# A change to a kernel

A Trainium2 kernel in Tile for eight cores. Each change is traced through the code before it is run; then its result is given, and at the end why.

## The inputs

From the reference program:

~~~python
kernel_name = 'mk_xattn_ffn_d1_seqx_r8_af38a8'
~~~

The reference program's inputs, by name, type and shape, before any split over the cores:

~~~text
x: bfloat16 [16, 256, 128]
ctx_1024: bfloat16 [16, 1601, 128]
L0_xattn_q_w: bfloat16 [128, 128]
L0_xattn_q_b: bfloat16 [128]
L0_xattn_k_w: bfloat16 [128, 128]
L0_xattn_k_b: bfloat16 [128]
L0_xattn_v_w: bfloat16 [128, 128]
L0_xattn_v_b: bfloat16 [128]
L0_xattn_o_w: bfloat16 [128, 128]
L0_xattn_o_b: bfloat16 [128]
L0_ffn_router_w: bfloat16 [8, 128]
L0_ffn_w1: bfloat16 [8, 128, 512]
L0_ffn_w2: bfloat16 [8, 512, 128]
~~~

## The kernel

This version passes the check below. Lines that stand in the diff are not repeated here, as marked.

~~~python
import ml_dtypes
import numpy as np
from concourse import bass, mybir
from concourse.libnrt import CoreAddress, get_dma_mask_from_physical, logical_to_physical_core_id
F32 = mybir.dt.float32
BF = mybir.dt.bfloat16
I32 = mybir.dt.int32
AF = mybir.ActivationFunctionType
ALU = mybir.AluOpType
AX = mybir.AxisListType
ET = mybir.EngineType
NEG = -30000.0
SCALE = 8.0 ** -0.5
CAP = 1281.0
SAFE = 160.0
BIG = 3.0e38
def input_shard_spec():
    ax = ("core_a", "core_b", "hbm")
    return {"x": (ax, None, None), "ctx_1024": (ax, None, None)}
def _pack(cols):
    off, parts, n = {}, [], 0
    for k, a in cols.items():
        off[k] = (n, a.shape[1])
        n += a.shape[1]
        parts.append(a)
    return np.concatenate(parts, 1).astype(ml_dtypes.bfloat16), off
def _consts():
    p = np.arange(128)
    A, B = {}, {}
    pos = np.arange(256, dtype=np.float32)
    freq = 1.0 / 10000.0 ** (np.arange(4, dtype=np.float32) / 4)
    ang = pos[None, :] * freq[(p % 4)][:, None]
    sign = np.where(p % 8 < 4, -1.0, 1.0)[:, None]
    A["cos"] = np.cos(ang)
    A["sin"] = np.sin(ang) * sign
    A["hm"] = np.repeat((np.arange(4)[None, :] == ((p // 8) % 4)[:, None]).astype(float), 64, axis=1)
    A["hb"] = (np.arange(16)[None, :] == (p // 8)[:, None]).astype(float)
    m = np.zeros((128, 2, 2, 128))
    j = np.arange(128)
    for v in range(2):
        for hf in range(2):
            i = (32 * hf + p % 32)[:, None]
            ok = ((j < 64) & (j >= i) & (v == 0)) | ((j >= 64) & (j - 64 <= i))
            m[:, v, hf] = np.where(ok, 0.0, NEG)
    B["mask"] = m.reshape(128, 512)
    B["irep"] = (np.arange(32)[None, :] == (p % 32)[:, None]).astype(float)
    B["triu"] = (p[:, None] < p[None, :]).astype(float)
    B["ones"] = np.ones((128, 128))
    e = np.zeros((4, 32))
    for hh in range(4):
        e[hh, 8 * hh : 8 * hh + 8] = 1.0
    B["eo"] = np.broadcast_to(e.reshape(1, 128), (128, 128))
    mq = np.zeros((128, 2, 128))
    i = (p % 64)[:, None]
    for v in range(2):
        ok = ((j < 64) & (j >= i) & (v == 0)) | ((j >= 64) & (j - 64 <= i))
        mq[:, v] = np.where(ok, 0.0, NEG)
    B["mq"] = mq.reshape(128, 256)
    return _pack(A), _pack(B)
def kernel(tc, ins, outs):
    nc = tc.nc
    x, ctx = ins["x"], ins["ctx_1024"]
    out = outs[0]
    (caA, offA), (caB, offB) = _consts()
    tabA = nc.inline_tensor(caA, name="tabA")
    tabB = nc.inline_tensor(caB, name="tabB")
    rmask = np.zeros((8, 64), np.float32)
    for r in range(8):
        for q in range(8):
            rmask[r, q * 8 : q * 8 + 8] = 1.0 if q < r else 0.0
    rtab = nc.inline_tensor(rmask, name="rtab")
# ... lines 72 to 98 stand in the diff
        nc.scalar.dma_start(out=wn[:, 0, :], in_=ins["L0_xattn_q_w"][:, :])
        nc.sync.dma_start(out=cA[:], in_=tabA[:, :])
        nc.sync.dma_start(out=wn[:, 2, :], in_=ins["L0_xattn_v_w"][:, :])
# ... lines 102 to 146 stand in the diff
        xn = sb.tile([128, 4, 128], BF, name="xn")
        st = sb.tile([128, 4, 6], F32, name="st")
        mv = sb.tile([128, 4, 2], F32, name="mv")
        rs = sb.tile([128, 4], F32, name="rs")
        qr = sb.tile([128, 2, 256], BF, name="qr")
        qx = sb.tile([128, 2, 4, 4, 64], BF, name="qx")
        sq = sb.tile([128, 2, 2, 256], BF, name="sq")
        ra = sb.tile([128, 2, 2, 2, 256], BF, name="ra")
# ... lines 155 to 233 stand in the diff
            cp(
                vx[:, b].rearrange("k t g x -> k (t g) x").rearrange("k a (h x) -> k a h x", x=40)[:, :, :, 0:8],
                pv[:].rearrange("k t g h d -> k (t g) h d"),
            )
        maskv = C("mask").rearrange("p (v f k) -> p v f k", v=2, f=2)
# ... lines 239 to 287 stand in the diff
                            start=True,
                            stop=True,
                        )
# ... lines 291 to 310 stand in the diff
                flag[0:1, b : b + 1], engines=[ET.PE, ET.DVE, ET.Pool], min_val=0, max_val=128
            )[1]
            with tc.If(rv < 128, preferred_fallthrough_block=False):
                true_max(b)
# ... lines 315 to 353 stand in the diff
        st2 = sb.tile([128, 4, 6], F32, name="st2")
# ... lines 355 to 363 stand in the diff
        M = sb.tile([128, 4, 8], BF, name="M")
        sh = sb.tile([128, 4], F32, name="sh")
# ... lines 366 to 637 stand in the diff
        finv = fin[:].rearrange("p i d -> p (i d)")
        def region(piece, t, r):
            if piece == "b0":
                return (t[:, r, 0], finv[:, 0:256])
            if piece == "b1j0":
                return (t[:, r, 1, 0:128], finv[:, 256:384])
            return (t[:, r, 1, 128:256], finv[:, 384:512])
        with tc.collective(replica_groups=groups, shared_outs=[alls[:]], sems=4) as cc:
            for stage in ((0,), (1,), (2, 3)):
                for arm in tc.SwitchCoreId([ET.Pool], n=128):
                    lg0 = arm.logical - arm.logical % 8
                    rank = arm.logical % 8
                    t_phys = logical_to_physical_core_id(lg0)
                    if rank == 0:
                        if stage[0] == 0:
                            cc.wait_entry_barrier(synchronizes=[])
                        for k in stage:
                            piece, rr = pieces[k]
                            tot = 0
                            for r in range(rr.start, rr.stop):
                                m = get_dma_mask_from_physical(logical_to_physical_core_id(lg0 + r), t_phys)
                                tot += bin(m).count("1")
                            cc.wait_inc(cc.sems[k], tot, acquire=[region(piece, alls, rr)[0]])
                    else:
                        t = CoreAddress.from_physical(t_phys)
                        for k in stage:
                            piece, rr = pieces[k]
                            if rr.start <= rank < rr.stop:
                                dst, src = region(piece, alls, rank)
                                cc.remote_dma(
                                    dst,
                                    src,
                                    remote_sem=cc.sems[k],
                                    pid=t.pnc,
                                    routing_id=t.rid,
                                    dma_engine_mask=get_dma_mask_from_physical(arm.pa.phys, t_phys),
                                )
        ov = out.rearrange("(r b) (p j) d -> b p r (j d)", b=2, j=2)
        nc.sync.dma_start(out=ov[0, :, 1:8], in_=alls[:, 1:8, 0])
        for b in range(2):
            nc.scalar.dma_start(
                out=out[b].rearrange("(p j) d -> p j d", j=2), in_=fin[:, 2 * b : 2 * b + 2, :]
            )
        nc.sync.dma_start(out=ov[1, :, 1:4], in_=alls[:, 1:4, 1])
        nc.sync.dma_start(out=ov[1, :, 4:8], in_=alls[:, 4:8, 1])
~~~

## The check

Each version is built for the chip and then run in the instruction-level simulator with its race detector on. The run must end, and the outputs must be finite and agree with the reference within bounds. A version can fail by a data race, a semaphore race, a deadlock, NaN or inf, wrong values, a read of memory that it has not written, or a refusal by the build. The simulator fills memory that was never written with NaN and refuses most reads of bytes that still belong to an earlier tile. Tile gives a tile its slot at its first write; tiles of one tag take their slots in the order in which the code first writes them, while other ready work may be reordered; a deadlock over slots is found when the kernel is built. The race detector takes semaphore waits and drains, with what follows from them, as order. Queue order serves between TensorE's matmuls and transposes, except in the row-tile case below; on another engine it does not order a compute instruction's write after an earlier compute instruction's read, whatever the distance. It also counts as data races, when nothing orders them, two engines on one PSUM bank and 32-partition quadrant, reads included; two matmuls from different row tiles of one tiling mode into one bank and quadrant; and two Pool instructions in which different Q7 cores both read or both write the same 16 partitions, the cores being counted from each operand's start partition. A wait on an engine's compute instruction covers its earlier compute instructions. Most reads of SBUF or PSUM bytes last written under another tensor's name are refused, padding included.

## Change 1, to the kernel above

~~~diff
--- before.py
+++ after.py
@@ -72,27 +72,32 @@
     groups = [list(range(8))]
     with (
         tc.sbuf_pool(name="sb", bufs=1) as sb,
-        tc.psum_pool(name="pbig", bufs=3) as pbig,
+        tc.psum_pool(name="pbig", bufs=1) as pbig,
         tc.psum_pool(name="psm", bufs=2) as psm,
+        tc.manual_schedule(engines={ET.PE, ET.Activation, ET.DVE, ET.Pool}),
     ):
+        V, P_, T = nc.vector, nc.gpsimd, nc.tensor
         nc.scalar.preload_act_table_set("natural_log_exp_and_others")
         xt = sb.tile([128, 2, 2, 128], BF, name="xt")
         ct = sb.tile([128, 2, 2, 128], BF, name="ct")
         cA = sb.tile([128, caA.shape[1]], BF, name="cA")
         cB = sb.tile([128, caB.shape[1]], BF, name="cB")
         wn = sb.tile([128, 4, 128], BF, name="wn")
-        bcol = sb.tile([128, 4], BF, name="bcol")
-        obr = sb.tile([1, 128], BF, name="obr")
         rwn = sb.tile([8, 128], BF, name="rwn")
         w1 = sb.tile([128, 8, 512], BF, name="w1")
         w2 = sb.tile([128, 8, 4, 128], BF, name="w2")
         rm = sb.tile([1, 8, 8], F32, name="rm")
+        brow = sb.tile([1, 4, 2, 128], BF, name="brow")
         def C(k):
             if k in offA:
                 a, n = offA[k]
                 return cA[:, a : a + n]
             a, n = offB[k]
             return cB[:, a : a + n]
+        def big(tag, shape, name):
+            return pbig.tile(shape, F32, name=name, tag=tag)
+        def sm(shape, name, dt=F32):
+            return psm.tile(shape, dt, name=name, tag="sm")
         nc.sync.dma_start(out=xt[:], in_=x.rearrange("b (p j) d -> p b j d", j=2))
         nc.scalar.dma_start(out=ct[:], in_=ctx[:, 0:256, :].rearrange("b (p j) d -> p b j d", j=2))
         nc.sync.dma_start(out=wn[:, 1, :], in_=ins["L0_xattn_k_w"][:, :])
@@ -102,45 +107,60 @@
         nc.sync.dma_start(out=cB[:], in_=tabB[:, :])
         nc.sync.dma_start(out=wn[:, 3, :], in_=ins["L0_xattn_o_w"][:, :])
         w1d, w2d = ins["L0_ffn_w1"], ins["L0_ffn_w2"]
-        pid = nc.sync.partition_id()
-        nc.sync.dma_start(out=rm[:].rearrange("o a b -> o (a b)"), in_=rtab[bass.ds(pid, 1), :])
         for q in range(2):
             nc.sync.dma_start(out=w1[:, 4 * q : 4 * q + 4, :], in_=w1d[4 * q : 4 * q + 4].rearrange("e h f -> h e f"))
         for q in range(2):
             nc.sync.dma_start(
                 out=w2[:, 4 * q : 4 * q + 4], in_=w2d[4 * q : 4 * q + 4].rearrange("e (p c) h -> p e c h", c=4)
             )
-        ident = sb.tile([128, 128], BF, name="ident")[:]
+        pid = nc.sync.partition_id()
+        nc.sync.dma_start(out=rm[:].rearrange("o a b -> o (a b)"), in_=rtab[bass.ds(pid, 1), :])
+        idp = sb.tile([128, 256], BF, name="idp")
+        ident = idp[:, 0:128]
+        wz = sb.tile([128, 512], BF, name="wz")
         vx = sb.tile([128, 2, 4, 4, 160], BF, name="vx")
         ctxT = sb.tile([128, 2, 320], BF, name="ctxT")
         kT = sb.tile([128, 2, 320], BF, name="kT")
         epsc = sb.tile([128, 1], F32, name="epsc")
         alls = sb.tile([128, 8, 2, 256], BF, name="alls")
-        mhalf = sb.tile([128, 2], F32, name="mhalf")
         lgp = sb.tile([128, 4, 16], F32, name="lgp")
         rep = sb.tile([128, 4, 8], F32, name="rep")
         onef = sb.tile([1, 128], F32, name="onef")
-        vbb = sb.tile([128, 128], BF, name="vbb")
-        brow = sb.tile([1, 2, 2, 128], BF, name="brow")
         onr = sb.tile([1, 256], BF, name="onr")
-        for i, k in ((1, "k"), (0, "q")):
-            nc.gpsimd.dma_start(out=brow[:, i, 0, :], in_=ins[f"L0_xattn_{k}_b"].rearrange("(o d) -> o d", o=1))
-        def bias_load(i):
-            k = "kqvo"[i]
-            nc.gpsimd.dma_start(out=bcol[:, i : i + 1], in_=ins[f"L0_xattn_{k}_b"].rearrange("(p o) -> p o", o=1))
-        nc.gpsimd.memset(ident, 0.0)
-        nc.gpsimd.affine_select(
+        mhalf = sb.tile([128, 2], F32, name="mhalf")
+        ebase = sb.tile([128, 2, 128], F32, name="ebase")
+        U32 = mybir.dt.uint32
+        V.memset(wz[:].bitcast(U32), 0)
+        V.memset(idp[:].bitcast(U32), 0)
+        def row_load(k, i):
+            P_.dma_start(out=brow[:, i, 0, :], in_=ins[f"L0_xattn_{k}_b"].rearrange("(o d) -> o d", o=1))
+        row_load("k", 1)
+        row_load("q", 0)
+        P_.affine_select(
             out=ident, in_=ident, compare_op=ALU.not_equal, fill=1.0, base=0, pattern=[[-1, 128]], channel_multiplier=1
         )
-        bias_load(2)
-        bias_load(3)
-        nc.gpsimd.dma_start(out=obr[:], in_=ins["L0_xattn_o_b"].rearrange("(o d) -> o d", o=1))
-        nc.gpsimd.dma_start(out=rwn[:], in_=ins["L0_ffn_router_w"][:, :])
-        nc.vector.memset(onr[:], 1.0)
-        nc.vector.memset(ctxT[:, :, 0:64], 0.0)
-        nc.vector.memset(kT[:, :, 0:64], 0.0)
-        nc.vector.memset(epsc[:], 1e-5)
-        nc.vector.memset(vx[:, 0].rearrange("p b c d -> p (b c d)").bitcast(mybir.dt.uint32), 0)
+        P_.affine_select(
+            out=idp[:, 128:256].rearrange("p (a h e) -> p a h e", h=2, e=4),
+            in_=idp[:, 128:256].rearrange("p (a h e) -> p a h e", h=2, e=4),
+            compare_op=ALU.not_equal,
+            fill=1.0,
+            base=-4,
+            pattern=[[-8, 16], [4, 2], [-1, 4]],
+            channel_multiplier=1,
+        )
+        row_load("v", 2)
+        row_load("o", 3)
+        P_.dma_start(out=rwn[:], in_=ins["L0_ffn_router_w"][:, :])
+        P_.memset(ebase[:], float(np.exp(SCALE)))
+        V.memset(epsc[:], 1e-5)
+        V.memset(onr[:], 1.0)
+        V.memset(ctxT[:, :, 0:64], 0.0)
+        V.memset(kT[:, :, 0:64], 0.0)
+        V.memset(vx[:, 0].rearrange("p b c d -> p (b c d)").bitcast(U32), 0)
+        V.memset(lgp[:], BIG)
+        V.memset(rep[:], BIG)
+        V.memset(onef[:], 1.0)
+        V.memset(mhalf[:], -0.5)
         wT = sb.tile([128, 2, 256], BF, name="wT")
         wvo = sb.tile([128, 2, 128], BF, name="wvo")
         xnT = sb.tile([128, 2, 256], BF, name="xnT")
@@ -155,79 +175,104 @@
         ke = sb.tile([128, 2, 256], BF, name="ke")
         hmv = C("hm").rearrange("p (h q) -> p h q", h=4)
         csv = cA[:, 0:512].rearrange("p (v s) -> p v s", v=2)
-        def ctx_T(b):
-            pc = psm.tile([128, 2, 128], BF, name=f"pc{b}", tag="sm")
+        wps = big("C", [128, 2, 512], "wps")
+        def warm(dst, n=1):
+            for _ in range(n):
+                T.matmul(dst, wz[:, 0:128], wz[:], start=True, stop=True, skip_group_check=True)
+        def tiles(b):
+            return (2 * b, 2 * b + 1)
+        def bsl(b):
+            return slice(2 * b, 2 * b + 2)
+        def ctx_T(b, cp):
+            pc = sm([128, 2, 128], f"pc{b}", BF)
             for j in range(2):
-                nc.tensor.transpose(pc[:, j, :], ct[:, b, j, :], ident)
-            nc.scalar.copy(ctxT[:, b, 64:320].rearrange("d (p j) -> d j p", j=2), pc[:])
-        def ln1_stats(b):
-            for i in (2 * b, 2 * b + 1):
-                nc.vector.bn_stats(st[:, i, :], xt[:, b, i % 2, :])
-            for i in (2 * b, 2 * b + 1):
-                nc.vector.bn_aggr(mv[:, i, :], st[:, i, :])
+                T.transpose(pc[:, j, :], ct[:, b, j, :], ident)
+            cp(ctxT[:, b, 64:320].rearrange("d (p j) -> d j p", j=2), pc[:])
+        def ln1_bn(b):
+            for i in tiles(b):
+                V.bn_stats(st[:, i, :], xt[:, b, i % 2, :])
+        def ln1_aggr(b):
+            for i in tiles(b):
+                V.bn_aggr(mv[:, i, :], st[:, i, :])
         def ln1_rs(b):
-            bs = slice(2 * b, 2 * b + 2)
-            nc.scalar.activation(rs[:, bs], mv[:, bs, 1], AF.Ln, bias=epsc[:], scale=1.0)
-            nc.scalar.activation(rs[:, bs], rs[:, bs], AF.Exp, scale=-0.5)
+            nc.scalar.activation(rs[:, bsl(b)], mv[:, bsl(b), 1], AF.Ln, bias=epsc[:], scale=1.0)
+            nc.scalar.activation(rs[:, bsl(b)], rs[:, bsl(b)], AF.Exp, scale=-0.5)
         def ln1_apply(b, eng):
-            for i in (2 * b, 2 * b + 1):
+            for i in tiles(b):
                 eng.tensor_scalar(
                     xn[:, i, :], xt[:, b, i % 2, :], mv[:, i, 0:1], rs[:, i : i + 1], ALU.subtract, ALU.mult
                 )
-        def x_T(b):
-            px = psm.tile([128, 2, 128], BF, name=f"px{b}", tag="sm")
+        def x_T(b, cp):
+            px = sm([128, 2, 128], f"px{b}", BF)
             for j in range(2):
-                nc.tensor.transpose(px[:, j, :], xn[:, 2 * b + j, :], ident)
-            nc.scalar.copy(xnT[:, b, :].rearrange("d (p j) -> d j p", j=2), px[:])
-        def bias_mm(pq, i):
-            for v in range(2):
-                nc.tensor.matmul(
-                    pq[:, v, :], brow[:, i, v, :], onr[:], start=(v == 0), stop=False, skip_group_check=True
-                )
+                T.transpose(px[:, j, :], xn[:, 2 * b + j, :], ident)
+            cp(xnT[:, b, :].rearrange("d (p j) -> d j p", j=2), px[:])
         def proj(pq, i, rhs):
             for v in range(2):
-                nc.tensor.matmul(
-                    pq[:, v, :], wT[:, i, 128 * v : 128 * v + 128], rhs, start=False, stop=True, skip_group_check=True
+                T.matmul(
+                    pq[:, v, :],
+                    wT[:, i, 128 * v : 128 * v + 128],
+                    rhs,
+                    start=(v == 0),
+                    stop=False,
+                    skip_group_check=True,
                 )
+            for v in range(2):
+                T.matmul(pq[:, v, :], brow[:, i, v, :], onr[:], start=False, stop=True, skip_group_check=True)
         def rope(eng, src, i, b, dst, cs):
             eng.tensor_tensor(ra[:, i, b, :, cs], src[:, :, cs], csv[:, :, cs], ALU.mult)
             eng.tensor_tensor(dst, ra[:, i, b, 0, cs], ra[:, i, b, 1, cs], ALU.add)
         def expand_q(b, t0, t1):
             n = t1 - t0
             src = qr[:, b, 64 * t0 : 64 * t1].rearrange("p (t q) -> p t q", q=64)
-            nc.vector.tensor_tensor(
+            V.tensor_tensor(
                 qx[:, b, t0:t1],
                 src.unsqueeze(2).to_broadcast([128, n, 4, 64]),
                 hmv.unsqueeze(1).to_broadcast([128, n, 4, 64]),
                 ALU.mult,
             )
         flag = sb.tile([1, 2], I32, name="flag")
-        def check_mm(b):
-            pn = psm.tile([128, 512], F32, name=f"pn{b}", tag="sm")
+        pns, oks = {}, {}
+        def squares(b):
+            V.tensor_tensor(sq[:, 0, b], kT[:, b, 64:320], kT[:, b, 64:320], ALU.mult)
+            V.tensor_tensor(sq[:, 1, b], qr[:, b], qr[:, b], ALU.mult)
+        def check_a(b):
+            pn = pns[b] = sm([128, 512], f"pn{b}")
             for i in range(2):
                 for j in range(2):
-                    nc.tensor.matmul(
+                    T.matmul(
                         pn[:, 16 * (2 * i + j) : 16 * (2 * i + j) + 16],
                         sq[:, i, b, 128 * j : 128 * j + 128],
                         C("hb"),
                         start=True,
                         stop=True,
                     )
+        def check_b(b):
             mx = sb.tile([128, 1], F32, name=f"mx{b}")
-            ok = sb.tile([128, 1], BF, name=f"ok{b}")
-            nc.vector.tensor_reduce(mx[:], pn[:, 0:64], axis=AX.X, op=ALU.max)
-            nc.vector.tensor_scalar(ok[:], mx[:], SAFE, None, ALU.is_le)
-            nc.tensor.matmul(pn[0:1, 256:257], ok[:], C("ones")[:, 0:1], start=True, stop=True)
-            nc.vector.tensor_copy(flag[:, b : b + 1], pn[0:1, 256:257])
+            ok = oks[b] = sb.tile([128, 1], BF, name=f"ok{b}")
+            V.tensor_reduce(mx[:], pns[b][:, 0:64], axis=AX.X, op=ALU.max)
+            V.tensor_scalar(ok[:], mx[:], SAFE, None, ALU.is_le)
+        def check_c(b):
+            T.matmul(pns[b][0:1, 256:257], oks[b][:], C("ones")[:, 0:1], start=True, stop=True)
+            V.tensor_copy(flag[:, b : b + 1], pns[b][0:1, 256:257])
         def v_mm(b):
-            pv = psm.tile([128, 4, 4, 4, 8], F32, name=f"pv{b}", tag="sm")
+            pv = sm([128, 4, 4, 4, 8], f"pv{b}")
+            T.matmul(
+                pv[:].rearrange("k t g h d -> k t (g h d)"),
+                onr[:, 0:128],
+                brow[:, 2, 0, :].unsqueeze(1).to_broadcast([1, 4, 128]),
+                start=True,
+                stop=False,
+                skip_group_check=True,
+            )
             for t in range(4):
-                nc.tensor.matmul(
+                T.matmul(
                     pv[:, t].rearrange("k g h d -> k (g h d)"),
                     ctxT[:, b, 64 * t : 64 * t + 128],
                     wvo[:, 0, :],
-                    start=True,
+                    start=False,
                     stop=True,
+                    skip_group_check=True,
                 )
             return pv
         def v_evac(b, pv, cp):
@@ -239,49 +284,52 @@
         mqv = C("mq").rearrange("p (v k) -> p v k", v=2)
         irep, eo = C("irep"), C("eo")
         Pt, Sd = {}, {}
-        def scores(b, tp):
-            S = [pbig.tile([128, 2, 2, 4, 64], F32, name=f"S{b}{tp}{gp}", tag="big") for gp in range(2)]
-            for ti in range(2):
-                t = 2 * tp + ti
-                for g in range(4):
-                    r = slice(32 * g, 32 * g + 32)
-                    nc.tensor.matmul(
-                        S[g // 2][:, g % 2, ti],
-                        kT[r, b, 64 * t : 64 * t + 128],
-                        qx[r, b, t],
-                        start=(ti == 0),
-                        stop=False,
-                        skip_group_check=True,
-                    )
+        def mask_mm(b, tp, gp):
+            S = Sd[b, tp, gp] = big("AB"[gp], [128, 2, 2, 4, 64], f"S{b}{tp}{gp}")
             for ti in range(2):
                 for half in range(2):
                     v = 1 if (tp == 0 and ti == 0) else 0
-                    for g in range(4):
-                        r = slice(32 * g, 32 * g + 32)
-                        nc.tensor.matmul(
-                            S[g // 2][:, g % 2, ti, :, 32 * half : 32 * half + 32],
+                    for gi in range(2):
+                        r = slice(32 * (2 * gp + gi), 32 * (2 * gp + gi) + 32)
+                        T.matmul(
+                            S[:, gi, ti, :, 32 * half : 32 * half + 32],
                             maskv[r, v, half, :],
                             irep[r, :].unsqueeze(1).to_broadcast([32, 4, 32]),
-                            start=False,
-                            stop=(half == 1 and ti == 1),
+                            start=(half == 0 and ti == 0),
+                            stop=False,
                             skip_group_check=True,
                         )
-            Sd[b, tp] = S
-        def exps(b, tp):
-            S = Sd[b, tp]
-            for gp in range(2):
-                P = sb.tile([128, 2, 2, 4, 64], BF, name=f"P{b}{tp}{gp}")
-                Pt[b, tp, gp] = P
-                nc.scalar.activation(P[:], S[gp][:], AF.Exp, scale=SCALE)
-        ebase = sb.tile([128, 2, 128], F32, name="ebase")
+        def kq_mm(b, tp, gp):
+            S = Sd[b, tp, gp]
+            for ti in range(2):
+                t = 2 * tp + ti
+                for gi in range(2):
+                    r = slice(32 * (2 * gp + gi), 32 * (2 * gp + gi) + 32)
+                    T.matmul(
+                        S[:, gi, ti],
+                        kT[r, b, 64 * t : 64 * t + 128],
+                        qx[r, b, t],
+                        start=False,
+                        stop=(ti == 1),
+                        skip_group_check=True,
+                    )
+        def exps(b, tp, gp):
+            P = Pt[b, tp, gp] = sb.tile([128, 2, 2, 4, 64], BF, name=f"P{b}{tp}{gp}")
+            nc.scalar.activation(P[:], Sd[b, tp, gp][:], AF.Exp, scale=SCALE)
+        def scores(b, tp, gp):
+            mask_mm(b, tp, gp)
+            kq_mm(b, tp, gp)
+            exps(b, tp, gp)
         def true_max(b):
+            QR = sm([128, 4, 128], "QR")
+            Q = QR[:, 0:2, :]
+            R = QR[:, 2:3, :].rearrange("p a c -> p (a c)").bitcast(BF).rearrange("p (a c) -> p a c", a=2)
             for t in range(4):
                 v = 1 if t == 0 else 0
                 for g in range(4):
                     r = slice(32 * g, 32 * g + 32)
-                    Q = psm.tile([128, 2, 128], F32, name="Q", tag="sm")
                     for hp in range(2):
-                        nc.tensor.matmul(
+                        T.matmul(
                             Q[:, hp, :],
                             qx[r, b, t, 2 * hp : 2 * hp + 2, :].rearrange("p h q -> p (h q)"),
                             kT[r, b, 64 * t : 64 * t + 128],
@@ -291,20 +339,15 @@
                     m = sb.tile([128, 2], F32, name="fm", tag="fm", bufs=2)
                     D = sb.tile([128, 2, 128], F32, name="fd", tag="fd", bufs=2)
                     E = sb.tile([128, 2, 128], BF, name="fe", tag="fe", bufs=2)
-                    nc.vector.tensor_tensor(
-                        D[:], Q[:], mqv[:, v, :].unsqueeze(1).to_broadcast([128, 2, 128]), ALU.add
-                    )
-                    nc.vector.tensor_reduce(m[:], D[:], axis=AX.X, op=ALU.max)
-                    nc.vector.tensor_tensor(
-                        D[:], D[:], m[:].unsqueeze(2).to_broadcast([128, 2, 128]), ALU.subtract
-                    )
-                    nc.gpsimd.tensor_tensor(E[:], ebase[:], D[:], ALU.pow)
-                    R = psm.tile([128, 2, 128], BF, name="R", tag="sm")
+                    V.tensor_tensor(D[:], Q, mqv[:, v, :].unsqueeze(1).to_broadcast([128, 2, 128]), ALU.add)
+                    V.tensor_reduce(m[:], D[:], axis=AX.X, op=ALU.max)
+                    V.tensor_tensor(D[:], D[:], m[:].unsqueeze(2).to_broadcast([128, 2, 128]), ALU.subtract)
+                    P_.tensor_tensor(E[:], ebase[:], D[:], ALU.pow)
                     for hp in range(2):
-                        nc.tensor.transpose(R[:, hp, :], E[:, hp, :], ident)
-                    nc.vector.tensor_copy(
+                        T.transpose(R[:, hp, :], E[:, hp, :], ident)
+                    V.tensor_copy(
                         Pt[b, t // 2, g // 2][:, g % 2, t % 2].rearrange("k h q -> k (h q)"),
-                        R[:].rearrange("k a c -> k (a c)"),
+                        R.rearrange("k a c -> k (a c)"),
                     )
         def guard(b):
             (rv,) = nc.values_load_multi_w_load_instructions(
@@ -315,39 +358,36 @@
         cn = sb.tile([128, 2, 256], BF, name="cn")
         cds = {}
         def pv_den(b, tp):
-            if tp == 0:
-                cds[b] = psm.tile([128, 2, 256], F32, name=f"cd{b}", tag="sm")
-            cd = cds[b]
+            cd = cds["t"][:, b].rearrange("p (v s) -> p v s", v=2)
+            for hh in range(4):
+                for g in range(4):
+                    T.matmul(
+                        cd[32 * g : 32 * g + 32, 1, 128 * tp : 128 * tp + 128],
+                        eo[:, 32 * hh : 32 * hh + 32],
+                        Pt[b, tp, g // 2][:, g % 2, :, hh, :],
+                        start=(tp == 0 and hh == 0),
+                        stop=False,
+                        skip_group_check=True,
+                    )
             for hh in range(4):
                 for ti in range(2):
                     t = 2 * tp + ti
                     for g in range(4):
-                        nc.tensor.matmul(
+                        T.matmul(
                             cd[32 * g : 32 * g + 32, 0, 64 * t : 64 * t + 64],
                             vx[:, b, t, g, 32 * hh : 32 * hh + 32],
                             Pt[b, tp, g // 2][:, g % 2, ti, hh, :],
-                            start=(tp == 0 and ti == 0 and hh == 0),
-                            stop=False,
+                            start=False,
+                            stop=(tp == 1 and hh == 3 and ti == 1),
                             skip_group_check=True,
                         )
-            for hh in range(4):
-                for g in range(4):
-                    nc.tensor.matmul(
-                        cd[32 * g : 32 * g + 32, 1, 128 * tp : 128 * tp + 128],
-                        eo[:, 32 * hh : 32 * hh + 32],
-                        Pt[b, tp, g // 2][:, g % 2, :, hh, :],
-                        start=False,
-                        stop=(tp == 1 and hh == 3),
-                        skip_group_check=True,
-                    )
         def norm(b, tp):
-            cd = cds[b]
+            cd = cds["t"][:, b].rearrange("p (v s) -> p v s", v=2)
             ts = slice(128 * tp, 128 * tp + 128)
             rd = sb.tile([128, 128], F32, name=f"rd{b}{tp}")
-            nc.vector.reciprocal(rd[:], cd[:, 1, ts])
-            nc.vector.tensor_tensor(cn[:, b, ts], cd[:, 0, ts], rd[:], ALU.mult)
+            V.reciprocal(rd[:], cd[:, 1, ts])
+            V.tensor_tensor(cn[:, b, ts], cd[:, 0, ts], rd[:], ALU.mult)
         x1 = sb.tile([128, 4, 128], F32, name="x1")
-        hf = sb.tile([128, 4, 128], F32, name="hf")
         hb = sb.tile([128, 4, 128], BF, name="hb")
         hT = sb.tile([128, 2, 256], BF, name="hT")
         acc = sb.tile([128, 4, 128], F32, name="acc")
@@ -355,9 +395,10 @@
         mv2 = sb.tile([128, 4, 2], F32, name="mv2")
         ve = sb.tile([128, 4], F32, name="ve")
         rs2 = sb.tile([128, 4], F32, name="rs2")
-        xb = sb.tile([128, 4, 128], F32, name="xb")
-        obc = sb.tile([128, 1], F32, name="obc")
+        r1 = sb.tile([128, 4], F32, name="r1")
+        m1 = sb.tile([128, 4], F32, name="m1")
         x1T = sb.tile([128, 2, 256], F32, name="x1T")
+        rwT = sb.tile([128, 8], BF, name="rwT")
         rcT = sb.tile([128, 8], F32, name="rcT")
         m8 = sb.tile([128, 4, 8], F32, name="m8")
         mr = sb.tile([128, 4, 16], F32, name="mr")
@@ -366,272 +407,255 @@
         Gp = sb.tile([128, 4, 8], F32, name="Gp")
         def cnj(b):
             return cn[:, b, :].rearrange("d (p j) -> d j p", j=2)
-        def tiles(b):
-            return (2 * b, 2 * b + 1)
-        def bsl(b):
-            return slice(2 * b, 2 * b + 2)
-        def x1T_mm(b):
-            pt = psm.tile([128, 2, 128], F32, name=f"pt{b}", tag="sm")
-            nc.tensor.matmul(pt[:], wvo[:, 1, :], cnj(b), start=True, stop=False, skip_group_check=True)
+        def router_rows():
+            prw = sm([128, 8], "prw")
+            T.matmul(prw[:], rwn[:], ident[0:8, 0:8], start=True, stop=False, skip_group_check=True)
+            V.tensor_scalar(rwT[:], prw[:], -1.0 / 128, None, ALU.mult)
+            T.matmul(prw[:], C("ones"), rwT[:], start=False, stop=True, skip_group_check=True)
+            V.tensor_copy(rcT[:], prw[:])
+        pops = {}
+        def x1_pre(b):
+            pp = pops[b] = sm([128, 2, 2, 128], f"po{b}")
+            kw = dict(stop=False, skip_group_check=True)
+            T.matmul(pp[:, 0], ident, xt[:, b], start=True, **kw)
+            T.matmul(
+                pp[:, 0], onr[:, 0:128], brow[:, 3, 0, :].unsqueeze(1).to_broadcast([1, 2, 128]), start=False, **kw
+            )
+            T.matmul(pp[:, 1], brow[:, 3, 0, :], onr[:], start=False, **kw)
             for j in range(2):
-                nc.tensor.matmul(pt[:, j, :], xt[:, b, j, :], ident, start=False, stop=True, skip_group_check=True)
-            nc.vector.tensor_scalar(x1T[:, b, :], pt[:].rearrange("d j p -> d (j p)"), obc[:], None, ALU.add)
+                T.matmul(pp[:, 1, j], xt[:, b, j, :], ident, start=False, **kw)
+        def x1_mm(b):
+            pp = pops[b]
+            kw = dict(start=False, stop=True, skip_group_check=True)
+            for j in range(2):
+                T.matmul(pp[:, 0, j], cnj(b)[:, j, :], wvo[:, 1, :], **kw)
+            T.matmul(pp[:, 1], wvo[:, 1, :], cnj(b), **kw)
+        def x1_evac(b):
+            V.tensor_copy(x1[:, bsl(b)], pops[b][:, 0])
+        def x1T_evac(b, cp):
+            cp(x1T[:, b, :].rearrange("d (j p) -> d j p", j=2), pops[b][:, 1])
         def logit_mm(b):
-            pl = psm.tile([128, 2, 8], F32, name=f"pl{b}", tag="sm")
+            pl = sm([128, 2, 8], f"pl{b}")
             for j in range(2):
-                nc.tensor.matmul(pl[:, j, :], x1T[:, b, 128 * j : 128 * j + 128], rcT[:], start=True, stop=True)
+                T.matmul(pl[:, j, :], x1T[:, b, 128 * j : 128 * j + 128], rcT[:], start=True, stop=True)
             return pl
-        def top_a(b, pl):
-            nc.vector.tensor_copy(lgp[:, bsl(b), 0:8], pl[:])
-            for i in tiles(b):
-                nc.vector.max(m8[:, i, :], lgp[:, i, 0:8])
-        def top_b(b):
-            nc.vector.tensor_copy(rep[:, bsl(b), 0:2], m8[:, bsl(b), 0:2])
-            for i in tiles(b):
-                nc.vector.match_replace(
+        def top(b, pl):
+            V.tensor_copy(lgp[:, bsl(b), 0:8], pl[:])
+            for i in tiles(b):
+                V.max(m8[:, i, :], lgp[:, i, 0:8])
+            V.tensor_copy(rep[:, bsl(b), 0:2], m8[:, bsl(b), 0:2])
+            for i in tiles(b):
+                V.match_replace(
                     out=mr[:, i, :], in_to_replace=rep[:, i, :], in_values=lgp[:, i, :], imm_value=-BIG
                 )
-            nc.vector.tensor_scalar(M[:, bsl(b)], mr[:, bsl(b), 0:8], -BIG, 0.5, ALU.is_equal, ALU.mult)
-        def x1_mm(b):
-            po = psm.tile([128, 2, 128], F32, name=f"po{b}", tag="sm")
-            for j in range(2):
-                nc.tensor.matmul(po[:, j, :], cnj(b)[:, j, :], wvo[:, 1, :], start=True, stop=True)
-            nc.vector.tensor_tensor(x1[:, bsl(b)], po[:], xb[:, bsl(b)], ALU.add)
+            V.tensor_scalar(M[:, bsl(b)], mr[:, bsl(b), 0:8], -BIG, 0.5, ALU.is_equal, ALU.mult)
         def ln2_stats(b):
             for i in tiles(b):
-                nc.vector.bn_stats(st2[:, i, :], x1[:, i, :])
-            for i in tiles(b):
-                nc.vector.bn_aggr(mv2[:, i, :], st2[:, i, :])
+                V.bn_stats(st2[:, i, :], pops[b][:, 0, i % 2])
+            for i in tiles(b):
+                V.bn_aggr(mv2[:, i, :], st2[:, i, :])
         def ln2_rs(b):
-            nc.gpsimd.tensor_scalar(ve[:, bsl(b)], mv2[:, bsl(b), 1], 1e-5, None, ALU.add)
-            nc.gpsimd.tensor_tensor(rs2[:, bsl(b)], ve[:, bsl(b)], mhalf[:], ALU.pow)
+            P_.tensor_scalar(ve[:, bsl(b)], mv2[:, bsl(b), 1], 1e-5, None, ALU.add)
+            P_.tensor_tensor(rs2[:, bsl(b)], ve[:, bsl(b)], mhalf[:], ALU.pow)
         def ln2_apply(b):
             for i in tiles(b):
-                nc.vector.tensor_scalar(
+                V.tensor_scalar(
                     hb[:, i, :], x1[:, i, :], mv2[:, i, 0:1], rs2[:, i : i + 1], ALU.subtract, ALU.mult
                 )
-        def h_T(b):
-            ph = psm.tile([128, 2, 128], BF, name=f"ph{b}", tag="sm")
+        def h_T(b, cp):
+            ph = sm([128, 2, 128], f"ph{b}", BF)
             for j in range(2):
-                nc.tensor.transpose(ph[:, j, :], hb[:, 2 * b + j, :], ident)
-            nc.vector.tensor_copy(hT[:, b, :].rearrange("d (j p) -> d j p", j=2), ph[:])
+                T.transpose(ph[:, j, :], hb[:, 2 * b + j, :], ident)
+            cp(hT[:, b, :].rearrange("d (j p) -> d j p", j=2), ph[:])
         def acc_init(b):
-            for i in tiles(b):
-                nc.gpsimd.tensor_scalar(
-                    hf[:, i, :], x1[:, i, :], mv2[:, i, 0:1], rs2[:, i : i + 1], ALU.subtract, ALU.mult
+            P_.tensor_scalar(r1[:, bsl(b)], rs2[:, bsl(b)], 1.0, None, ALU.add)
+            P_.tensor_tensor(m1[:, bsl(b)], rs2[:, bsl(b)], mv2[:, bsl(b), 0], ALU.mult)
+            for i in tiles(b):
+                P_.tensor_scalar(
+                    acc[:, i, :], x1[:, i, :], r1[:, i : i + 1], m1[:, i : i + 1], ALU.mult, ALU.subtract
                 )
-            nc.gpsimd.tensor_tensor(acc[:, bsl(b)], x1[:, bsl(b)], hf[:, bsl(b)], ALU.add)
         def gate_a(b):
-            nc.vector.tensor_reduce(sh[:, bsl(b)], m8[:, bsl(b), 0:2], axis=AX.X, op=ALU.add)
-            nc.vector.tensor_scalar(sh[:, bsl(b)], sh[:, bsl(b)], 0.5, None, ALU.mult)
-            for i in tiles(b):
-                nc.vector.tensor_scalar(
+            V.tensor_reduce(sh[:, bsl(b)], m8[:, bsl(b), 0:2], axis=AX.X, op=ALU.add)
+            V.tensor_scalar(sh[:, bsl(b)], sh[:, bsl(b)], 0.5, None, ALU.mult)
+            for i in tiles(b):
+                V.tensor_scalar(
                     Gp[:, i, :], lgp[:, i, 0:8], sh[:, i : i + 1], rs2[:, i : i + 1], ALU.subtract, ALU.mult
                 )
         def gate_b():
             nc.scalar.activation(Gp[:], Gp[:], AF.Tanh)
-            nc.vector.scalar_tensor_tensor(Gp[:], Gp[:], 1.0, M[:], ALU.add, ALU.mult)
+            V.scalar_tensor_tensor(Gp[:], Gp[:], 1.0, M[:], ALU.add, ALU.mult)
         w1v = w1[:].rearrange("h e (p c) -> h e c p", c=4)
         fin = sb.tile([128, 4, 128], BF, name="fin")
         G = sb.tile([128, 4, 8], F32, name="G")
         hids = {}
         def mm1(b, e):
-            H = pbig.tile([128, 4, 256], F32, name="H", tag="big")
+            H = big("ABC"[(8 * b + e) % 3], [128, 4, 256], "H")
             for c in range(4):
-                nc.tensor.matmul(H[:, c, :], w1v[:, e, c, :], hT[:, b, :], start=True, stop=True)
+                T.matmul(H[:, c, :], w1v[:, e, c, :], hT[:, b, :], start=True, stop=True)
             hid = sb.tile([128, 4, 256], BF, name="hid", tag="hid", bufs=16)
             nc.scalar.activation(hid[:], H[:], AF.Silu)
             hids[b, e] = hid
         def mm2(b, e, js, O=None):
             hid = hids[b, e]
             if O is None:
-                O = psm.tile([128, len(js), 128], F32, name="O", tag="sm")
+                O = sm([128, len(js), 128], "O")
             for n, j in enumerate(js):
                 for c in range(4):
-                    nc.tensor.matmul(
+                    T.matmul(
                         O[:, n, :], hid[:, c, 128 * j : 128 * j + 128], w2[:, e, c, :], start=(c == 0), stop=(c == 3)
                     )
             for n, j in enumerate(js):
                 i = 2 * b + j
                 dst = fin if e == 7 else acc
-                nc.vector.scalar_tensor_tensor(
+                V.scalar_tensor_tensor(
                     dst[:, i, :], O[:, n, :], G[:, i, e : e + 1], acc[:, i, :], ALU.mult, ALU.add
                 )
-        V = nc.vector
         lo, hi, al = slice(0, 128), slice(128, 256), slice(0, 256)
-        with tc.manual_schedule(engines={ET.PE, ET.Activation, ET.DVE, ET.Pool}):
-            bp = brow[:].rearrange("o i v (a h d) -> o i v a h d", h=2, d=4)
-            for h in range(2):
-                for i in range(2):
-                    nc.gpsimd.tensor_copy(bp[:, i, 1, :, h, :], bp[:, i, 0, :, 1 - h, :])
-            ln1_stats(0)
-            ln1_rs(0)
-            ctx_T(0)
-            wps = pbig.tile([128, 2, 512], F32, name="wps", tag="big")
-            pk0 = pbig.tile([128, 2, 256], F32, name="pk0", tag="big")
-            pq0 = pbig.tile([128, 2, 256], F32, name="pq0", tag="big")
-            def w_T(i):
-                nc.tensor.matmul(wps[:, i, 0:128], wn[:, i, :], ident, start=True, stop=True)
-                wv = wT[:, i, :].rearrange("d (v a h e) -> d v a h e", v=2, h=2, e=4)
-                nc.scalar.copy(wT[:, i, 0:128], wps[:, i, 0:128])
-                pv_ = wps[:, i, 0:128].rearrange("d (a h e) -> d a h e", h=2, e=4)
-                for h in range(2):
-                    V.tensor_copy(wv[:, 1, :, h, :], pv_[:, :, 1 - h, :])
-            w_T(1)
-            ln1_stats(1)
-            ln1_rs(1)
-            ln1_apply(0, V)
-            w_T(0)
-            x_T(0)
-            bias_mm(pk0, 1)
-            proj(pk0, 1, ctxT[:, 0, 64:320])
-            bias_mm(pq0, 0)
-            proj(pq0, 0, xnT[:, 0, :])
-            ln1_apply(1, nc.gpsimd)
-            rope(V, pk0, 1, 0, kT[:, 0, 64:192], lo)
-            rope(V, pq0, 0, 0, qr[:, 0, lo], lo)
-            expand_q(0, 0, 2)
-            ctx_T(1)
-            pwv = psm.tile([128, 128], F32, name="ps_wv", tag="sm")
-            nc.tensor.matmul(pwv[:], wn[:, 2, :], ident, start=True, stop=True)
-            nc.scalar.copy(wvo[:, 0, :], pwv[:])
-            pk1 = psm.tile([128, 2, 256], F32, name="pk1", tag="sm")
-            bias_mm(pk1, 1)
-            proj(pk1, 1, ctxT[:, 1, 64:320])
-            nc.scalar.copy(ke[:], pk1[:])
-            scores(0, 0)
-            pv0 = v_mm(0)
-            v_evac(0, pv0, nc.scalar.copy)
-            x_T(1)
-            exps(0, 0)
-            rope(nc.gpsimd, ke[:], 1, 1, kT[:, 1, 64:320], al)
-            rope(V, pk0, 1, 0, kT[:, 0, 192:320], hi)
-            rope(V, pq0, 0, 0, qr[:, 0, hi], hi)
-            expand_q(0, 2, 4)
-            scores(0, 1)
-            exps(0, 1)
-            pq1 = psm.tile([128, 2, 256], F32, name="pq1", tag="sm")
-            bias_mm(pq1, 0)
-            proj(pq1, 0, xnT[:, 1, :])
-            nc.gpsimd.tensor_tensor(sq[:, 0, 0], kT[:, 0, 64:320], kT[:, 0, 64:320], ALU.mult)
-            nc.gpsimd.tensor_tensor(sq[:, 1, 0], qr[:, 0], qr[:, 0], ALU.mult)
-            rope(V, pq1, 0, 1, qr[:, 1, al], al)
-            expand_q(1, 0, 4)
-            nc.gpsimd.memset(ebase[:], float(np.exp(SCALE)))
-            nc.gpsimd.memset(mhalf[:], -0.5)
-            check_mm(0)
-            scores(1, 0)
-            nc.gpsimd.tensor_tensor(sq[:, 0, 1], kT[:, 1, 64:320], kT[:, 1, 64:320], ALU.mult)
-            nc.gpsimd.tensor_tensor(sq[:, 1, 1], qr[:, 1], qr[:, 1], ALU.mult)
-            ps3 = psm.tile([128, 128], F32, name="ps_wo", tag="sm")
-            nc.tensor.matmul(ps3[:], wn[:, 3, :], ident, start=True, stop=True)
-            V.tensor_copy(wvo[:, 1, :], ps3[:])
-            guard(0)
-            exps(1, 0)
-            nc.gpsimd.memset(vx[:, 1].rearrange("p b c d -> p (b c d)").bitcast(mybir.dt.uint32), 0)
-            pv_den(0, 0)
-            check_mm(1)
-            scores(1, 1)
-            exps(1, 1)
-            norm(0, 0)
-            pv_den(0, 1)
-            nc.gpsimd.tensor_copy(vbb[:], bcol[:, 2:3].to_broadcast([128, 128]))
-            nc.gpsimd.memset(lgp[:], BIG)
-            nc.gpsimd.memset(rep[:], BIG)
-            nc.gpsimd.memset(onef[:], 1.0)
-            norm(0, 1)
-            pv1 = v_mm(1)
-            v_evac(1, pv1, V.tensor_copy)
-            guard(1)
-            nc.scalar.preload_act_table_set("silu_and_others")
-            pob = psm.tile([128, 512], F32, name="pob", tag="sm")
-            nc.tensor.matmul(pob[:, 0:128], vbb[:], wvo[:, 1, :], start=True, stop=False)
-            nc.tensor.matmul(pob[:, 0:128], C("ones")[0:1, :], obr[:], start=False, stop=True)
-            nc.tensor.matmul(pob[:, 128:129], wvo[:, 1, :], bcol[:, 2:3], start=True, stop=False)
-            nc.tensor.matmul(pob[:, 128:129], ident, bcol[:, 3:4], start=False, stop=True)
-            V.tensor_tensor(
-                xb[:],
-                xt[:].rearrange("p b j d -> p (b j) d"),
-                pob[:, 0:128].unsqueeze(1).to_broadcast([128, 4, 128]),
-                ALU.add,
-            )
-            V.tensor_copy(obc[:], pob[:, 128:129])
-            x1_mm(0)
-            ln2_stats(0)
-            ln2_rs(0)
-            nc.gpsimd.memset(alls[:].rearrange("p a b c -> p (a b c)").bitcast(mybir.dt.uint32), 0)
-            pv_den(1, 0)
-            norm(1, 0)
-            rsum = sb.tile([8, 1], F32, name="rsum")
-            rc = sb.tile([8, 128], F32, name="rc")
-            idf = sb.tile([8, 8], F32, name="idf")
-            V.tensor_reduce(rsum[:], rwn[:], axis=AX.X, op=ALU.add)
-            V.tensor_scalar(rsum[:], rsum[:], 1.0 / 128, None, ALU.mult)
-            V.tensor_scalar(rc[:], rwn[:], rsum[:], None, ALU.subtract)
-            V.tensor_copy(idf[:], ident[0:8, 0:8])
-            prw = psm.tile([128, 8], F32, name="prw", tag="sm")
-            nc.tensor.transpose(prw[:], rc[:], idf[:])
-            V.tensor_copy(rcT[:], prw[:])
-            ln2_apply(0)
-            h_T(0)
+        sc = nc.scalar.copy
+        vc = V.tensor_copy
+        warm(wps[:, 0], 7)
+        ln1_bn(0)
+        ln1_aggr(0)
+        ln1_bn(1)
+        ln1_rs(0)
+        ctx_T(0, vc)
+        T.matmul(wps[:, 0, 0:256], wn[:, 1, :], idp[:], start=True, stop=True)
+        sc(wT[:, 1, :], wps[:, 0, 0:256])
+        T.matmul(wps[:, 0, 256:512], wn[:, 0, :], idp[:], start=True, stop=True)
+        sc(wT[:, 0, :], wps[:, 0, 256:512])
+        ln1_apply(0, V)
+        ln1_aggr(1)
+        bp = brow[:].rearrange("o i v (a h d) -> o i v a h d", h=2, d=4)
+        for h in range(2):
+            vc(bp[:, 0:2, 1, :, h, :], bp[:, 0:2, 0, :, 1 - h, :])
+        pkq0 = big("B", [128, 2, 2, 256], "pkq0")
+        proj(pkq0[:, 0], 1, ctxT[:, 0, 64:320])
+        x_T(0, sc)
+        proj(pkq0[:, 1], 0, xnT[:, 0, :])
+        ln1_rs(1)
+        ctx_T(1, sc)
+        for i in range(2):
+            T.matmul(wps[:, 1, 128 * i : 128 * i + 128], wn[:, 2 + i, :], ident, start=True, stop=True)
+        sc(wvo[:].rearrange("p a b -> p (a b)"), wps[:, 1, 0:256])
+        rope(V, pkq0[:, 0], 1, 0, kT[:, 0, 64:192], lo)
+        rope(V, pkq0[:, 1], 0, 0, qr[:, 0, lo], lo)
+        expand_q(0, 0, 2)
+        pkq1 = big("C", [128, 2, 2, 256], "pkq1")
+        proj(pkq1[:, 0], 1, ctxT[:, 1, 64:320])
+        sc(ke[:], pkq1[:, 0])
+        ln1_apply(1, P_)
+        mask_mm(0, 0, 0)
+        pv0 = v_mm(0)
+        v_evac(0, pv0, sc)
+        kq_mm(0, 0, 0)
+        exps(0, 0, 0)
+        rope(V, pkq0[:, 0], 1, 0, kT[:, 0, 192:320], hi)
+        rope(V, pkq0[:, 1], 0, 0, qr[:, 0, hi], hi)
+        x_T(1, vc)
+        scores(0, 0, 1)
+        proj(pkq1[:, 1], 0, xnT[:, 1, :])
+        expand_q(0, 2, 4)
+        squares(0)
+        rope(P_, ke[:], 1, 1, kT[:, 1, 64:320], al)
+        scores(0, 1, 0)
+        check_a(0)
+        rope(V, pkq1[:, 1], 0, 1, qr[:, 1, al], al)
+        check_b(0)
+        expand_q(1, 0, 4)
+        scores(0, 1, 1)
+        check_c(0)
+        guard(0)
+        scores(1, 0, 0)
+        cds["t"] = big("C", [128, 2, 512], "cd")
+        pv_den(0, 0)
+        scores(1, 0, 1)
+        squares(1)
+        P_.memset(vx[:, 1].rearrange("p b c d -> p (b c d)").bitcast(U32), 0)
+        check_a(1)
+        check_b(1)
+        check_c(1)
+        pv1 = v_mm(1)
+        v_evac(1, pv1, vc)
+        norm(0, 0)
+        pv_den(0, 1)
+        scores(1, 1, 0)
+        norm(0, 1)
+        scores(1, 1, 1)
+        x1_pre(0)
+        x1_mm(0)
+        guard(1)
+        nc.scalar.preload_act_table_set("silu_and_others")
+        ln2_stats(0)
+        ln2_rs(0)
+        x1_evac(0)
+        pv_den(1, 0)
+        x1T_evac(0, vc)
+        router_rows()
+        ln2_apply(0)
+        h_T(0, vc)
+        acc_init(0)
+        mm1(0, 0)
+        mm1(0, 1)
+        norm(1, 0)
         pv_den(1, 1)
+        pl0 = logit_mm(0)
         norm(1, 1)
-        x1T_mm(1)
+        x1_pre(1)
+        x1_mm(1)
+        mm1(0, 2)
+        x1T_evac(1, vc)
+        ln2_stats(1)
+        ln2_rs(1)
         pl1 = logit_mm(1)
-        top_a(1, pl1)
-        top_b(1)
-        x1T_mm(0)
-        pl0 = logit_mm(0)
-        top_a(0, pl0)
-        top_b(0)
-        pcnt = psm.tile([1, 8], F32, name="pcnt", tag="sm")
+        top(1, pl1)
+        top(0, pl0)
+        x1_evac(1)
+        pcnt = sm([1, 8], "pcnt")
         for i in range(4):
-            nc.tensor.matmul(pcnt[:], C("ones")[:, 0:1], M[:, i, :], start=(i == 0), stop=(i == 3))
+            T.matmul(pcnt[:], C("ones")[:, 0:1], M[:, i, :], start=(i == 0), stop=(i == 3))
         mine = sb.tile([1, 8], F32, name="mine")
         V.tensor_copy(mine[:], pcnt[:])
         every = sb.tile([1, 8, 8], F32, name="every")
         ev = sb.tile([1, 8, 8], F32, name="ev")
         offs = sb.tile([1, 8], F32, name="offs")
-        acc_init(0)
         with tc.collective(replica_groups=groups, shared_outs=[every[:]], sems=1) as cc:
             (recv,) = cc.sems
             n = cc.remote_dma_broadcast_einops(every[:], mine[:], remote_sem=recv, repeat="R p f -> S p R f")
-            x1_mm(1)
-            ln2_stats(1)
-            ln2_rs(1)
             ln2_apply(1)
-            h_T(1)
+            h_T(1, vc)
+            gate_a(0)
+            gate_a(1)
+            acc_init(1)
+            P_.memset(alls[:].rearrange("p a b c -> p (a b c)").bitcast(U32), 0)
+            mm1(0, 3)
+            mm1(0, 4)
+            gate_b()
+            mm1(0, 5)
+            pr = sm([128, 4, 8], "pr")
+            for b in range(2):
+                for j in range(2):
+                    i = 2 * b + j
+                    terms = [(C("triu"), M[:, 2 * b, :]), (C("triu"), M[:, 2 * b + 1, :])]
+                    if j == 1:
+                        terms.append((ident, M[:, 2 * b, :]))
+                    if b == 1:
+                        terms += [(C("ones"), M[:, 0, :]), (C("ones"), M[:, 1, :])]
+                    for k, (l, r) in enumerate(terms):
+                        T.matmul(pr[:, i, :], l, r, start=(i == 0 and k == 0), stop=False, skip_group_check=True)
             cc.wait_inc(recv, n, acquire=[every[:]])
-        gate_a(0)
-        gate_a(1)
-        gate_b()
-        acc_init(1)
-        pr = psm.tile([128, 4, 8], F32, name="pr", tag="sm")
-        for b in range(2):
-            for j in range(2):
-                i = 2 * b + j
-                terms = [(C("triu"), M[:, 2 * b, :]), (C("triu"), M[:, 2 * b + 1, :])]
-                if j == 1:
-                    terms.append((ident, M[:, 2 * b, :]))
-                if b == 1:
-                    terms += [(C("ones"), M[:, 0, :]), (C("ones"), M[:, 1, :])]
-                for k, (l, r) in enumerate(terms):
-                    nc.tensor.matmul(
-                        pr[:, i, :], l, r, start=(i == 0 and k == 0), stop=False, skip_group_check=True
-                    )
         V.tensor_tensor(ev[:], every[:], rm[:], ALU.mult)
         V.tensor_reduce(offs[:], ev[:].rearrange("o r e -> o e r"), axis=AX.X, op=ALU.add)
-        nc.tensor.matmul(
+        T.matmul(
             pr[:], onef[:], offs[:].unsqueeze(1).to_broadcast([1, 4, 8]), start=False, stop=True, skip_group_check=True
         )
         V.scalar_tensor_tensor(G[:], pr[:], 0.5 * CAP, Gp[:], ALU.is_lt, ALU.mult)
-        for e in range(8):
-            mm1(0, e)
+        mm1(0, 6)
+        mm1(0, 7)
         for e in range(8):
             mm1(1, e)
             mm2(0, e, (0, 1))
         for j in range(2):
-            O8 = pbig.tile([128, 8, 128], F32, name="O8", tag="big")
+            O8 = big("BC"[j], [128, 8, 128], "O8")
             for e in range(8):
                 mm2(1, e, (j,), O8[:, e : e + 1, :])
         pieces = (("b0", slice(1, 8)), ("b1j0", slice(1, 8)), ("b1j1", slice(1, 4)), ("b1j1", slice(4, 8)))
~~~

### Trace

1. The hunks in order.
- Hunk 1: `pbig` goes from bufs=3 to bufs=1 and its tags become A, B, C; `psm` stays at bufs=2. `tc.manual_schedule` over PE, Activation, DVE and Pool now covers the whole body. `brow` becomes [1,4,2,128]; `bcol` and `obr` go.
- Hunk 2: `idp` [128,256] holds the identity and a swap; `wz` is added; memsets move to VectorE.
- Hunk 3: `wps` on C and `warm`; `proj` puts its bias last; `check_mm` splits in three; `v_mm` carries a bias row.
- Hunk 4: `mask_mm` then `kq_mm` on A/B; `true_max` uses one `QR` bank.
- Hunks 5 and 6: `pv_den` runs its denominator first, into a `cd` on C shared by both batches; `po` holds x1 and its transpose in one bank.
- Hunk 7: helper functions and the main sequence are rewritten, with `H` on "ABC"[(8b+e)%3] and `O8` on B, C.

2. PSUM space. Each of A, B, C is at most [128,1024] fp32, 4 KiB or 2 banks, so 6 banks. "sm" is 2 slots of one bank. The total is 8 of 8, which fits.

3. Is the swap half of `idp` right? The select is zero at p = 4 + 8a - 4h + e, that is 8a + 4(1-h) + e. A matmul of `wn[:, 1, :]` with `idp` puts column 8a+4(1-h)+e at position (a,h,e). The old copies wrote `pv_[:, :, 1 - h, :]`, the same permutation. VectorE writes `idp` whole before Pool's selects, under the same tile.

4. Who writes `brow` before its reads? `row_load` fills v=0 of rows 0 to 3. The two `vc(bp[:, 0:2, 1, :, h, :], ...)` copies fill v=1 of rows 0 and 1. `v_mm` and `x1_pre` read only v=0 of rows 2 and 3, so nothing unwritten is read.

5. Accumulation bits. In `proj`, v=0 starts and clears its 2 KiB bank; v=1 finds clear bits and overwrites; the bias adds. `pkq0[:, 0]` and `pkq0[:, 1]` are separate banks. In `mask_mm` the first matmul per gi starts, the other three land on clear columns, and `kq_mm` adds over all 512. `pv_den` starts per quadrant at tp=0, hh=0 on the denominator; numerator columns are then clear. The Trainium skill's PSUM page has a first_mm matmul clear the whole bank over the quadrants written, and these orders respect that.

6. Do row tiles meet in a bank? In S each gi is 2·4·64·4 = 2048 bytes, so row tile g owns a bank. In `true_max`, successive g write one Q bank, but VectorE's `V.tensor_tensor(D[:], Q, ...)` reads between them, and the next write must wait for that read. Both Q and R lie in one tile, whose same-bank accesses by different engines are serialized. No conflict there.

7. Tags A, B, C in order. C: `wps`, `pkq1`, `cd`, then `H` of (0,2). The last reads of `wps` by ScalarE precede `pkq1`; VectorE's `rope(V, pkq1[:, 1], ...)` precedes `cd`; `norm(1, 1)` precedes `mm1(0, 2)`. B: `pkq0` ends with the hi ropes, written before `scores(0, 0, 1)`. A carries scores and then `H` of (0,0). Every release is earlier in each queue than the next claim.

8. Tag "sm", early trips, two slots: `pc0`, `px0`, `pc1`, `pv0`, `px1`, `pn0`. Each is evacuated before the second next one is first written: `pc0` by `vc` before `pc1`, `px0` by `sc` before `pv0`, and `pv0` by `v_evac` before `pn0`. Middle trips: `QR` in `guard(0)`, then `pn1`, `pv1`, `po0`. At `guard(1)` `po0` is live and `QR` takes the other slot, so two suffice. `po0` ends with `x1T_evac(0, vc)`, and `prw` and `ph0` are each evacuated at once.

9. Later trips of "sm". After `ph0` the written sequence is:
- `pl0 = logit_mm(0)`, first write of `pl0`. Its only reader is `V.tensor_copy(lgp[:, bsl(b), 0:8], pl[:])` inside `top(0, pl0)`.
- `x1_pre(1)`, first write of `po1`. Its last reader is `x1_evac(1)`, which copies `pops[b][:, 0]`.
- `pl1 = logit_mm(1)`, first write of `pl1`.
- `top(1, pl1)`, `top(0, pl0)`, `x1_evac(1)`, all on VectorE in that order.

10. Can `pl1` get a slot? With bufs=2, `pl0` holds one and `po1` the other. `x1T_evac(1, vc)` and `ln2_stats(1)` do read `po1` earlier, but they do not end it, because `x1_evac(1)` still follows. So PE's first matmul into `pl1` needs either `top(0, pl0)`'s copy or `x1_evac(1)`. Both stand behind `top(1, pl1)` in the VectorE order, and its first instruction reads `pl1`. The chain is `pl1` write → slot release → `top(0)` or `x1_evac(1)` → `top(1)` → `pl1` write, a cycle.

11. Could reordering break it? Copying `pl0` before `pl1` would be legal by data, since it needs only `pl0`. But ET.DVE is in `manual_schedule`, which fixes the written order on VectorE. A smaller `pl` does not help either: PSUM tiles are padded to one bank and the tag has two slots. Before the change `logit_mm(1)` was followed directly by its `top_a`, and `x1_mm` did not hold a bank across it, so at most two "sm" tiles lived there.

12. Remaining places, briefly. `pcnt`, `ph1` and `pr` follow with at most two live. The last read of `pr` is the `G` computation, and `O` for e=0 comes after that. `O8` on B waits for ScalarE's Silu of an earlier H; that is in order.

13. Weighing. Arithmetic, bits and operand legality hold in the printed lines. The three live "sm" tiles `pl0`, `po1`, `pl1` over two slots, under a fixed VectorE order, form a certain cycle on every schedule. A deadlock over slots is expected to be reported when the kernel is built, before any simulated run. The doubt left is whether the manual schedule truly pins VectorE.

Verdict before the run: it deadlocks (chance of passing: 5 in 100).

### Result

The version deadlocked.

~~~text
concourse.bass_interp.DeadlockException: Deadlock detected!
Tile pl1_1135 (needed by I-1136, InstMatmult from kernel.py::440) is waiting for a slot of tag 'sm' of pool 'psm' (bufs=2); all of that tag's slots are held by pl0_1106, po1_1112.
If the tiles on a line above must be live at the same time, raise bufs= for their tag or give some of them another tag.
Core 0, ins I-1137, InstMatmult from kernel.py::440 deadlocked waiting for instruction I-1136, InstMatmult from kernel.py::440 to start in instruction I-1137
Core 0, ins I-1138, InstTensorCopy from kernel.py::443 deadlocked waiting for instruction I-1137, InstMatmult from kernel.py::440 to complete in instruction I-1138
Core 0, ins I-1138, InstTensorCopy from kernel.py::443 deadlocked waiting for instruction I-1136, InstMatmult from kernel.py::440 to complete in instruction I-1138
Core 0, ins I-1139, InstMax from kernel.py::445 deadlocked waiting for instruction I-1138, InstTensorCopy from kernel.py::443 to complete in instruction I-1139
Core 0, ins I-1140, InstMax from kernel.py::445 deadlocked waiting for instruction I-1138, InstTensorCopy from kernel.py::443 to complete in instruction I-1140
Core 0, ins I-1140, InstMax from kernel.py::445 deadlocked waiting for instruction I-1139, InstMax from kernel.py::445 to start in instruction I-1140
Core 0, ins I-1141, InstTensorCopy from kernel.py::446 deadlocked waiting for instruction I-1140, InstMax from kernel.py::445 to complete in instruction I-1141
Core 0, ins I-1141, InstTensorCopy from kernel.py::446 deadlocked waiting for instruction I-1139, InstMax from kernel.py::445 to complete in instruction I-1141
Core 0, ins I-1142, InstMatchReplace from kernel.py::448 deadlocked waiting for instruction I-1141, InstTensorCopy from kernel.py::446 to complete in instruction I-1142
Core 0, ins I-1142, InstMatchReplace from kernel.py::448 deadlocked waiting for instruction I-1138, InstT
~~~

## Trying a fix

Step 10 already found this cycle: I-1136 is the matmul of `logit_mm(1)` that waits for a slot for `pl1`, `pl0` and `po1` are the holders, and I-1138 is the copy that heads `top(1, pl1)`. Putting `top(0, pl0)` first releases a slot without `pl1`.

~~~diff
--- before.py
+++ after.py
@@ -608,6 +608,6 @@
         ln2_rs(1)
         pl1 = logit_mm(1)
+        top(0, pl0)
         top(1, pl1)
-        top(0, pl0)
         x1_evac(1)
         pcnt = sm([1, 8], "pcnt")
~~~

The copy that ends `pl0` no longer stands behind a reader of `pl1`, so `pl1` takes its slot beside `po1`: two tiles for two slots. `pcnt` follows the copy of `pl1`, and `x1_evac(1)` frees `po1` before `ph1`. The two calls write disjoint slices, so values stay. Eight banks remain in use. The doubt left is a second fault in the long rewrite, such as a race or a value bound, that the deadlock hid. Chance of passing: 84 in 100.

The patched version passed the check.

The run confirms that exchanging the two calls removes the slot cycle, and that no second fault in the rewrite shows in the check; it was not run on a chip. The patch cures the fault for the check and adds no wait. It gives up only the written order in which batch 1's selection came first on VectorE. The printed code shows no other place to mend. The run tests the hunks together, so no single one is proven.

## Why change 1 failed

The deciding rule is stated with the check: tiles of one tag are first written in the order of the code, so a third tile needs a slot whose last reader can run without it. The limit of two comes from `bufs=2` on `psm`; the fixed VectorE order comes from `tc.manual_schedule`, which names ET.DVE.

A deadlock over slots is found when the kernel is built, so the failing version was never simulated.

On a chip. The build stops while the instructions are being ordered, so no program exists and nothing reaches a chip.

The trace in hindsight. The forecast was right, and steps 9 to 11 decided it.

Step 1 is false in its numbering: "Hunk 7: helper functions and the main sequence are rewritten". The diff has eight hunks, and that one is the eighth. The `po` code, listed under "Hunks 5 and 6", is in the eighth too, and so is the line that puts `cd` on tag C.

Step 11 rested on a reading of the builder, that `manual_schedule` "fixes the written order on VectorE". The deadlock supports it, and so does the pass after a change to nothing but that order; this answers the doubt left in step 13. The trace named no second fault.

To carry over. When a change interleaves two batches under a manual schedule, list for each tag the tiles live at every first write, and check that the last use of the tile in some slot can finish without waiting for the new tile, either directly or through an engine's written order.
